# A change to a kernel

A Trainium2 kernel in raw Bass. Each change is traced through the code before it is run; then its result is given, and at the end why.

## The inputs

From the reference program:

~~~python
kernel_name = 'mk_cond_resid_d4_seqx_r2_8cd747'
~~~

The reference program's inputs, by name, type and shape:

~~~text
x: float32 [8, 512, 512]
cond_1024: float32 [8, 512]
mask_Bx1x1xS_ff0: float32 [8, 1, 1, 512]
L0_cond_w_W: float32 [1024, 1024]
L0_cond_w_b: float32 [1024]
L0_cond_wx_W: float32 [512, 512]
L0_cond_wx_b: float32 [512]
L0_cond_wh_W: float32 [512, 512]
L0_cond_wh_b: float32 [512]
L1_cond_Wx: float32 [512, 512]
L1_cond_Wh: float32 [512, 512]
L1_cond_b: float32 [512]
L2_cond_Wx: float32 [512, 512]
L2_cond_Wh: float32 [512, 512]
L2_cond_b: float32 [512]
L3_cond_c_attn_w: float32 [512, 1536]
L3_cond_c_attn_b: float32 [1536]
L3_cond_c_proj_w: float32 [512, 512]
L3_cond_c_proj_b: float32 [512]
L3_cond_uk_w: float32 [512, 512]
L3_cond_uk_b: float32 [512]
L3_cond_uv_w: float32 [512, 512]
L3_cond_uv_b: float32 [512]
~~~

## The kernel

This version passes the check below. Parts that the changes do not touch are left out, as marked.

~~~python
from contextlib import ExitStack
import concourse.bass as bass
from concourse import mybir
F32 = mybir.dt.float32
ALU = mybir.AluOpType
ACT = mybir.ActivationFunctionType
AX = mybir.AxisListType
P = 128
B, T, D = 8, 512, 512
KC = D // P
CH = 16
NCH = T // CH
N = CH * B
G0 = 3 * KC
XW = G0 + KC
SLOTS = 2
LAG12 = [CH + 2, 2 * (CH + 2)]
STEPS = T + LAG12[1]
HR = 2 * CH
XR = 4
TILES = [(b, tc) for tc in range(T // P) for b in range(B)]
# ... lines 22 to 48 left out
HG = 4
HPG = 4
HD = P // HPG
QC = T // P
PER = HG * QC
UNITS = B * PER
EXTRAS = 2
FAR = 32
# ... lines 57 to 60 left out
RING = 3
MASK_STEP = T + 20
EARLY_V = [(0, 0), (0, 1), (0, 2), (1, 1), (1, 2)]
def tail_plan():
    v = [("v", u, c, k) for u, c in EARLY_V for k in range(KC)]
    image = [[("turn", 0, 0), ("turn", 0, 1)], [("turn", 0, 2), ("turn", 0, 3)]]
    image += [[("k", o)] for o in range(KC)]
    image += [[("turn", 1, 0), ("turn", 1, 1)], [("turn", 1, 2), ("turn", 1, 3)]]
    image += [[("image", k)] for k in range(KC)]
    pieces = [[x] for x in v[:8]] + image + [[x] for x in v[8:]]
    plan = {}
    for n in range(T + 1, STEPS):
        plan[n] = pieces.pop(0) if pieces else []
        if n >= T + LAG12[0] and len(layers_of(n)) == 1 and pieces and pieces[0][0][0] != "k":
            plan[n] = plan[n] + (pieces.pop(0) if len(pieces) > STEPS - 1 - n else [])
# ... lines 76 to 81 stand in the diff
        out.append(out[-1] + per_step(n))
    return out
def ring_parts(first):
    slot = first % HR
    head = min(CH, HR - slot)
    return [(0, slot, head)] + ([(head, 0, CH - head)] if head < CH else [])
# ... lines 88 to 91 left out
def columns_of(rows, j):
    return rows.rearrange("p g (q j r) -> p j g q r", q=KC, j=KC)[:, j]
def scan(nc, mem, sems, a):
# ... lines 95 to 103 left out
    tiles = TILES
    last0, last1 = T - CH, T + 2
    def tail_of(n, kind):
        return [x for x in TAIL.get(n, []) if x[0] == kind]
# ... lines 108 to 113 left out
    with nc.Block(no_gpsimd_drain=True) as block:
        @block.sync
        def _(sp):
            def load_tile(i):
                b, tc = tiles[i]
                if i >= XR:
                    sp.wait_ge(s.x_turned, i - XR + 1)
                slot = (i + 1) % XR
                sp.dma_start(mem.xrows[:, slot, :], a["x"][b, tc * P:(tc + 1) * P, :]).then_inc(s.x_in[slot], 16)
            def load_layer(l):
                for dst, src in ((mem.wx[l], a[f"L{l}_Wx"]), (mem.wh12[:, l - 1, :, :], a[f"L{l}_Wh"])):
                    sp.dma_start(dst[:, :, :], src.rearrange("(k p) n -> p k n", p=P)).then_inc(s.layer_in[l - 1], 16)
            for i in range(PRELOADED, len(tiles)):
# ... lines 127 to 130 left out
            sp.wait_ge(s.layer_in[0], 32)
            sp.wait_ge(s.layer_in[1], 32)
            sp.wait_ge(s.x_turned, len(tiles))
            for q, src in enumerate((a["qkv_b"][2 * D:3 * D], a["proj_b"])):
                sp.dma_start(mem.bias_tiles[:, q, :], src.partition_broadcast(P)).then_inc(s.bias_in, 16)
            def load_weights(dst, src, ready):
                sp.dma_start(dst[:, :, :], src.rearrange("(k p) n -> p k n", p=P)).then_inc(ready, 16)
            sp.wait_ge(s.fill_done, nfill[last0])
            load_weights(mem.w_qkv, a["qkv_w"], s.qkv_in)
            sp.wait_ge(s.update_done, T)
# ... lines 141 to 147 stand in the diff
                         allow_slow_non_contiguous=True).then_inc(s.mask_in, 16)
            sp.wait_ge(s.image_made, 1)
            load_weights(mem.w_proj, a["proj_w"], s.proj_in)
            for ready in (s.qkv_in, *s.image_in_rows, s.image_bias_in, s.proj_in):
                sp.wait_ge(ready, 16)
            sp.wait_ge(s.bias_in, 32)
            sp.wait_ge(s.mask_in, 32)
        @block.tensor
        def _(pe):
            def main0(n):
# ... lines 158 to 160 left out
                for k in range(KC):
                    for j in range(KC):
                        mm = pe.matmul(mem.ps0[32 * j:32 * j + B, 0:2 * P],
                                       state[:, k, :], columns_of(mem.wh0[:, k, 0:3:2, :], j),
                                       start=(k == 0), stop=(k == KC - 1))
                mm.then_inc(s.reset_done, 1)
                for k in range(KC):
                    for j in range(KC):
                        mm = pe.matmul(mem.ps0o[32 * j:32 * j + B, 0:P],
                                       state[:, k, :], columns_of(mem.wh0[:, k, 1:2, :], j),
                                       start=(k == 0), stop=(k == KC - 1))
                mm.then_inc(s.update_done, 1)
            def main12(n):
# ... lines 174 to 181 left out
                for k in range(KC):
                    for j in range(KC):
                        mm = pe.matmul(mem.ps12[32 * j:32 * j + B * len(ls), P * l0:P * l1],
# ... lines 185 to 187 left out
                mm.then_inc(s.main12_done, 1)
            def fills(n):
                if n >= 2 and nfill[n - 1]:
                    pe.wait_ge(s.fill_kept, nfill[n - 1])
                for f, (layer, c, g) in enumerate(fills_of(n)):
# ... lines 193 to 197 left out
                    for k in range(KC):
                        rows = stage[layer - 1][:, c % 2, k, :] if layer else mem.first[:, k, :]
                        for j in range(KC):
                            at = g * P + 32 * j
                            mm = pe.matmul(mem.fillps[n % 2][32 * j:32 * (j + 1), f * N:(f + 1) * N],
                                           mem.wx[layer][:, k, at:at + 32], rows,
                                           start=(k == 0), stop=(k == KC - 1))
                    mm.then_inc(s.fill_done, 1)
            def turn_tile(i):
                slot = (i + 1) % XR
                if i < PRELOADED:
                    pe.wait_ge(s.x_early_in, 16 * PRELOADED)
                else:
                    pe.wait_ge(s.x_in[slot], 16 * ((i - PRELOADED) // XR + 1))
                if i >= 3:
                    pe.wait_ge(s.x_kept, i - 2)
                for k in range(KC):
                    mm = pe.transpose(mem.tile_ps[i % 3][:, k * P:(k + 1) * P],
                                      mem.xrows[:, slot, k * P:(k + 1) * P], mem.ident[:, :])
                mm.then_inc(s.x_turned, 1)
            def early_v(u, c, k):
# ... lines 219 to 225 left out
                mm = pe.matmul(mem.vps[q % 2][:, :], X[:, k, u, c * P:(c + 1) * P], mem.w_qkv[:, k, 2 * D:3 * D],
                               start=(k == 0), stop=(k == KC - 1))
                if k == KC - 1:
                    mm.then_inc(s.v_made, 1)
            def turn_image(w, k):
                q = KC * w + k
                pe.wait_ge(s.image_in_rows[w], 16)
                pe.wait_ge(s.x_kept, len(tiles))
                if q >= 2:
                    pe.wait_ge(s.turn_kept, q - 1)
                for o in range(KC):
                    mm = pe.transpose(mem.xps[q % 2][:, o * P:(o + 1) * P],
                                      mem.image_rows[w][:, o, k * P:(k + 1) * P], mem.ident[:, :])
                mm.then_inc(s.turned, 1)
            def image_k(o):
                pe.wait_ge(s.turn_kept, KC)
                for k in range(KC):
                    mm = pe.matmul(mem.kps[:, B * o:B * (o + 1)], mem.image_T[:, k, o * P:(o + 1) * P],
                                   mem.condT[:, k, :], start=(k == 0), stop=(k == KC - 1))
# ... lines 245 to 252 stand in the diff
                for kind, *what in TAIL.get(n, []):
                    if kind == "v":
                        early_v(*what)
                    elif kind == "turn":
                        turn_image(*what)
# ... lines 258 to 272 left out
        def _(act):
# ... lines 274 to 287 left out
            for n in range(STEPS + 1):
                if n and layers_of(n - 1):
                    tanh12(n - 1)
                for i in tiles_of(n - 1):
                    b, tc = tiles[i]
                    act.wait_ge(s.x_turned, i + 1)
# ... lines 294 to 303 left out
                for _, w, k in tail_of(n - 1, "turn"):
# ... lines 305 to 308 left out
                    nc.scalar.copy(mem.image_T[:, k, :], mem.xps[q % 2][:, :]).then_inc(s.turn_kept, 1)
        @block.vector
        def _(dve):
            def pre12(n):
# ... lines 313 to 320 left out
                if len(ls) == 2 and at[0] // CH % 2 == at[1] // CH % 2 and at[0] % CH == at[1] % CH:
                    nc.vector.tensor_tensor(mem.sum12[:, :, :, :], turned[:, :, :, 0:B],
                                            xw12[:, :, at[0] // CH % 2, :, at[0] % CH, :], ALU.add).then_inc(s.pre12, 1)
                    return
                for l in ls:
                    ins = nc.vector.tensor_tensor(mem.sum12[:, l, :, :], turned[:, l, :, 0:B],
                                                  xw12[:, l, at[l] // CH % 2, :, at[l] % CH, :], ALU.add)
                ins.then_inc(s.pre12, 1)
            def keep_fills(n):
                dve.wait_ge(s.fill_done, nfill[n + 1])
                for f, (layer, c, g) in enumerate(fills_of(n)):
                    if layer == 0:
                        at = g if g < 2 * KC else g + KC
                        dst = xw0[:, c % SLOTS, at, :, :]
                        bias = BIAS_AT["w_b"] + g if g < 2 * KC else BIAS_AT["wx_b"] + g - 2 * KC
                    else:
                        dst = xw12[:, layer - 1, c % 2, g, :, :]
                        bias = BIAS_AT[f"b{layer}"] + g
                    ins = nc.vector.tensor_scalar(
# ... lines 340 to 342 left out
            def chunk_sum(layer, c):
# ... lines 344 to 353 left out
                for at, length, states in parts:
                    rows = slice(at, at + length)
                    in_x = X[:, :, :, c * CH + at:c * CH + at + length]
                    if layer < 2:
                        dst = stage[layer][:, c % 2, :, :].rearrange("p k (t b) -> p k t b", b=B)[:, :, rows, :]
                        old = before[:, :, rows, :] if layer else in_x.rearrange("p k b t -> p k t b")
                        ins = nc.vector.tensor_tensor(dst, old, states, ALU.add)
                    else:
                        ins = nc.vector.tensor_tensor(in_x, before[:, :, rows, :].rearrange("p k t b -> p k b t"),
                                                      states.rearrange("p k t b -> p k b t"), ALU.add)
                ins.then_inc(s.chunk_sum, 1)
            def step0(n):
# ... lines 366 to 372 left out
                nc.vector.tensor_tensor(
                    three[:, 0:3:2, :, :],
                    mem.tp0[:, 0:2 * P].rearrange("p (g q c) -> p g q c", g=2, c=32)[:, :, :, 0:B],
                    inputs[:, 0:3:2, :, :], ALU.add).then_inc(s.pre0, 1)
# ... lines 377 to 379 left out
                nc.vector.tensor_tensor(
                    three[:, 1, :, :],
                    mem.tp0[:, 2 * P:3 * P].rearrange("p (q c) -> p q c", c=32)[:, :, 0:B],
                    inputs[:, 1, :, :], ALU.add).then_inc(s.pre0o, 1)
                dve.wait_ge(s.gates0, n + 1)
                nc.vector.tensor_tensor(mem.gated0[:, :, :], mem.gates0[:, 0:KC, :],
                                        mem.pre0[:, 2 * KC:G0, :], ALU.mult).then_inc(s.gated0, 1)
                dve.wait_ge(s.gated0, n + 1)
                nc.vector.tensor_tensor(mem.mem0[:, :, :], mem.gated0[:, :, :],
                                        xw0[:, us, G0:XW, t, :], ALU.add).then_inc(s.memory0, 1)
                dve.wait_ge(s.update0, n + 1)
                nc.vector.tensor_tensor(mem.held0[:, :, :], mem.gates0[:, KC:2 * KC, :],
                                        state, ALU.mult).then_inc(s.held0, 1)
                dve.wait_ge(s.tanh0, n + 1)
                nc.vector.scalar_tensor_tensor(out=mem.fresh0[:, :, :], in0=mem.gates0[:, KC:2 * KC, :],
                                               scalar=1.0, in1=mem.tanh0[:, :, :],
                                               op0=ALU.subtract, op1=ALU.mult).then_inc(s.fresh0, 1)
# ... lines 397 to 402 left out
            for n in range(STEPS + 1):
# ... lines 404 to 415 left out
                for _, u, c, k in tail_of(n - 1, "v"):
                    if k == KC - 1:
# ... lines 418 to 420 left out
                        nc.vector.tensor_tensor(mem.v[:, u, c, :], mem.vps[q % 2][:, :], mem.bias_tiles[:, 0, :],
                                                ALU.add).then_inc(s.v_kept, 1)
                for _, o in tail_of(n - 1, "k"):
                    if o == KC - 1:
                        dve.wait_ge(s.image_k_made, KC)
                        col = BIAS_AT["uk_b"]
# ... lines 427 to 437 stand in the diff
                    nc.vector.memset(mem.neg_later[:, :, QC - 1:QC], HIGHEST)
                    for qc in range(QC - 1):
                        nc.vector.memset(mem.addends[:, TRI[qc]:TRI[qc] + 1], 0.0)
                    masked(nc, mem, s, dve, 0)
                    dve.wait_ge(s.drop_made, 1)
                if MASK_STEP < n <= MASK_STEP + QC:
                    ins = addends(nc, mem, n - MASK_STEP - 1)
                    if n == MASK_STEP + QC:
                        ins.then_inc(s.mask_used, 1)
                if n == MASK_STEP + QC + 1:
                    hidden_extreme(nc, mem, s, dve, 0)
        @block.gpsimd
        def _(pool):
            nc.gpsimd.memset(mem.k_image[:, :, :, :], 0.0).then_inc(s.image_zero, 1)
            nc.gpsimd.memset(mem.drop[:, :], -HIGHEST).then_inc(s.zeroed, 1)
# ... lines 453 to 481 stand in the diff
                    pool.wait_ge(s.head_made, 1)
            pool.wait_ge(s.image_k_kept, 1)
            pool.wait_ge(s.image_zero, 1)
            for g in range(HPG):
                rows = slice(HD * g, HD * (g + 1))
                nc.gpsimd.tensor_copy(mem.k_image[rows, :, :, g], mem.k_column[rows, :, :].rearrange("p h b -> p b h"))
def setup(nc, mem, sems, a):
# ... lines 489 to 491 left out
    loads = [(mem.wx[0][:, :, 0:D], rows_of(a["w_W"][0:D, 0:D])),
             (mem.wx[0][:, :, D:2 * D], rows_of(a["w_W"][0:D, D:2 * D])),
             (mem.wx[0][:, :, 2 * D:3 * D], rows_of(a["wx_W"]))]
    state_loads = [(mem.wh0[:, :, 0:2, :].rearrange("p k g c -> p k (g c)"), rows_of(a["w_W"][D:2 * D, :])),
                   (mem.wh0[:, :, 2, :], rows_of(a["wh_W"]))]
    names = {"w_b": "w_b", "wh_b": "wh_b", "wx_b": "wx_b", "b1": "L1_b", "b2": "L2_b",
             "qkv_b": "qkv_b", "proj_b": "proj_b", "uk_b": "uk_b", "uv_b": "uv_b"}
    with nc.Block(no_gpsimd_drain=True) as block:
        @block.sync
        def _(sp):
            for b in range(B):
                sp.dma_start(mem.xrows[CH * b:CH * (b + 1), 0, :], a["x"][b, 0:CH, :]).then_inc(s.first_in, 16)
            sp.dma_start(mem.cond_rows[0:B, :], a["cond"]).then_inc(s.small_in, 16)
# ... lines 505 to 508 left out
            sp.wait_ge(s.inputs_in[2], 16)
            for i in range(PRELOADED):
                b, tc = TILES[i]
                sp.dma_start(mem.xrows[:, i + 1, :], a["x"][b, tc * P:(tc + 1) * P, :]).then_inc(s.x_early_in, 16)
        @block.scalar
        def _(act):
            for q, (dst, src) in enumerate(loads):
                act.dma_start(dst, src).then_inc(s.inputs_in[q], 16)
            for dst, src in state_loads:
                act.dma_start(dst, src).then_inc(s.weights_in, 16)
            act.wait_ge(s.x_turned, 1)
            nc.scalar.copy(mem.first[:, :, :].rearrange("p k (t b) -> p k b t", b=B),
                           mem.xps[0][:, :].rearrange("p (k b t) -> p k b t", k=KC, b=B)).then_inc(s.copied, 1)
            act.wait_ge(s.weights_in, 16 * len(state_loads))
        @block.gpsimd
        def _(pool):
            nc.gpsimd.memset(mem.ident[:, :], 0.0).then_inc(s.ident, 1)
            pool.wait_ge(s.ident, 1)
            nc.gpsimd.affine_select(out=mem.ident[:, :], in_=mem.ident[:, :], compare_op=ALU.not_equal,
                                    fill=1.0, base=0, pattern=[[-1, P]],
                                    channel_multiplier=1).then_inc(s.ident, 1)
            nc.gpsimd.memset(mem.xw0[:, :, G0 - KC:G0, :, :], 0.0).then_inc(s.zeroed, 1)
        @block.tensor
        def _(pe):
            pe.wait_ge(s.ident, 2)
            pe.wait_ge(s.first_in, 16 * B)
            for k in range(KC):
                mm = pe.transpose(mem.xps[0][:, k * P:(k + 1) * P], mem.xrows[:, 0, k * P:(k + 1) * P], mem.ident[:, :])
            mm.then_inc(s.x_turned, 1)
# ... lines 538 to 545 left out
            for g in range(G0):
# ... lines 547 to 549 left out
                for k in range(KC):
                    for j in range(KC):
                        at = g * P + 32 * j
                        mm = pe.matmul(mem.fillps[g % 2][32 * j:32 * (j + 1), 0:N], mem.wx[0][:, k, at:at + 32],
                                       mem.first[:, k, :], start=(k == 0), stop=(k == KC - 1))
                mm.then_inc(s.fill_done, 1)
        @block.vector
        def _(dve):
# ... lines 558 to 573 left out
            for g in range(G0):
# ... lines 575 to 577 left out
                nc.vector.tensor_scalar(mem.xw0[:, 0, at, :, :],
                                        mem.fillps[g % 2][:, 0:N].rearrange("p (t b) -> p t b", b=B),
                                        mem.biasT[:, bias:bias + 1], None, ALU.add).then_inc(s.fill_kept, 1)
# ... lines 581 to 605 left out
def masked(nc, mem, s, dve, u):
# ... lines 607 to 609 left out
    nc.vector.tensor_scalar(mem.neg_far[:, :], mem.mask_all[:, :], -1.0, -MASK_OUT,
                            ALU.mult, ALU.add).then_inc(s.mask_made, 1)
    nc.vector.tensor_scalar(mem.far_col[:, :], mem.mask_col[:, :], -1.0, -MASK_OUT, ALU.mult, ALU.add)
    dve.wait_ge(s.mask_made, 2 * u + 1)
    for qc in range(QC - 1):
        ins = nc.vector.tensor_reduce(mem.neg_later[:, u % 2, qc:qc + 1], mem.neg_far[:, (qc + 1) * P:T], AX.X, ALU.min)
    ins.then_inc(s.mask_made, 1)
    dve.wait_ge(s.mask_made, 2 * u + 2)
    nc.vector.tensor_scalar(mem.later_max[:, u % 2, :], mem.neg_later[:, u % 2, :], -1.0, None,
                            ALU.mult).then_inc(s.masked_ready, 1)
# ... lines 620 to 634 left out
def attention(nc, mem, sems, a, out):
# ... lines 636 to 643 left out
    def image_of(i):
        return i // QC + 1 if i % QC == 0 and i // QC + 1 < B * HG else None
    def probs_blocks(i):
        u, hg, qc = unit(i)
        return [(g, k) for g in range(HPG) for k in range(qc + 1)]
    def keys_of(qc):
        return slice(0 if qc < QC - 1 else 1, 1 + P * (qc + 1))
    def image_scores(group):
        return mem.image_scores[:, group % 2, :]
    with nc.Block(no_gpsimd_drain=True) as block:
        @block.sync
        def _(sp):
            def load_mask(u):
                if u:
                    sp.wait_ge(s.mask_used, u)
# ... lines 659 to 665 stand in the diff
                for tc in range(QC):
                    if u + 1 < B:
                        sp.wait_ge(s.product_kept, place[u, "proj", tc] + 1)
                    else:
# ... lines 670 to 675 stand in the diff
            def product(u, kind, c):
                n = place[u, kind, c]
                if n:
                    pe.wait_ge(s.product_kept, n)
# ... lines 680 to 689 stand in the diff
                                       mem.w_qkv[:, k, 2 * D:3 * D], start=(k == 0), stop=(k == KC - 1))
                elif kind == "proj":
                    pe.wait_ge(s.weighed_kept, HG * (u + 1))
                    mm = project(bank, u, c, range(HG))
                elif kind == "rows":
                    for k in range(KC):
                        mm = pe.transpose(bank[:, k * P:(k + 1) * P], mem.X[:, k, u, c * P:(c + 1) * P], mem.ident[:, :])
                else:
                    at = (0 if kind == "q" else D) + c * P
                    for k in range(KC):
                        mm = pe.matmul(bank[:, :], mem.w_qkv[:, k, at:at + P], mem.X[:, k, u, :],
                                       start=(k == 0), stop=(k == KC - 1))
                mm.then_inc(s.product_done, 1)
            def project(bank, u, tc, groups):
                for k in groups:
                    mm = pe.matmul(bank[:, :], mem.attnT[u % 2][:, k, tc * P:(tc + 1) * P],
                                   mem.w_proj[:, k, :], start=(k == 0), stop=(k == HG - 1), skip_group_check=True)
                return mm
            def scores(i):
# ... lines 709 to 712 left out
                for g in range(HPG):
                    if i:
                        pe.wait_ge(s.scores_read, HPG * (i - 1) + g + 1)
                    rows = slice(HD * g, HD * (g + 1))
                    pe.matmul(mem.banks[g][:, 0:keys.stop - keys.start], mem.qT[rows, hg % 2, qc * P:(qc + 1) * P],
                              mem.kT[rows, hg % 2, keys], start=True, stop=True).then_inc(s.scores_done, 1)
# ... lines 719 to 723 left out
            def turn(v, first, last):
                u, hg, qc = unit(v)
                blocks = probs_blocks(v)
                for r in range(qc + 2)[first:last]:
# ... lines 728 to 730 left out
                    bank = mem.banks[4 + q % 2]
                    if r <= qc:
                        if r == 0:
                            pe.wait_ge(s.exps_done, HPG * (v + 1))
                        for x, (g, k) in enumerate(blocks[HPG * r:HPG * (r + 1)]):
                            mm = pe.transpose(bank[:, x * P:(x + 1) * P],
                                              mem.probs[qc][:, g, 1 + k * P:1 + (k + 1) * P], mem.ident[:, :])
                    else:
                        pe.wait_ge(s.sums_ready, v + 1)
                        pe.wait_ge(s.extras_in, v + 1)
                        pe.transpose(bank[:, P:2 * P], mem.shares[:, v % RING, :], mem.ident[:, :])
                        mm = pe.transpose(bank[0:EXTRAS * HPG, 0:P], mem.extras[:, v % RING, :], mem.ident[:, :])
                        if image_of(v) is not None:
                            mm = image_products(bank, 2 * P, image_of(v))
                    mm.then_inc(s.turned, 1)
            def weigh(v):
                u, hg, qc = unit(v)
                pe.wait_ge(s.turn_kept, ended[v + 1])
# ... lines 749 to 754 stand in the diff
                for g in range(HPG):
                    at = HD * (HPG * hg + g)
                    pe.matmul(mem.banks[7][HD * g:HD * (g + 1), cols], mem.v_extra[:, u % 2, at:at + HD],
                              mem.probs_extra[:, qc, :], start=True, stop=False, skip_group_check=True)
                for kc in range(qc + 1):
                    for g in range(HPG):
                        at = HD * (HPG * hg + g)
                        x = g * (qc + 1) + kc
                        mm = pe.matmul(mem.banks[7][HD * g:HD * (g + 1), cols], mem.v[:, u % 2, kc, at:at + HD],
                                       mem.probsT[v % 2][:, x * P:(x + 1) * P], start=False, stop=(kc == qc),
                                       skip_group_check=True)
                mm.then_inc(s.weighed, 1)
            product(0, "k", 0)
            product(0, "q", 0)
            image_products(mem.banks[4], 0, 0).then_inc(s.image_made, 1)
            pe.wait_ge(s.image_kept, 1)
            for i in range(UNITS + 3):
# ... lines 772 to 783 left out
                if i >= UNITS and i < UNITS + 2:
                    pe.wait_ge(s.scores_read, HPG * UNITS)
                    for tc in (0, 1) if i == UNITS else (2, 3):
                        project(mem.banks[tc], B - 1, tc, range(HG - 1))
# ... lines 788 to 793 left out
            pe.wait_ge(s.weighed_kept, HG * B)
            for tc in range(QC):
                project(mem.banks[tc], B - 1, tc, [HG - 1]).then_inc(s.projected, 1)
        @block.scalar
        def _(act):
            def exps(i):
                u, hg, qc = unit(i)
                slot = i % RING
# ... lines 802 to 808 stand in the diff
                    nc.scalar.activation(row, row, ACT.Exp, bias=mem.neg_max[:, slot, g:g + 1], scale=-1.0,
                                         accum_out=mem.sums[:, slot, g:g + 1]).then_inc(s.exps_done, 1)
            def keep_turn(v, first, last):
                u, hg, qc = unit(v)
                n = HPG * (qc + 1)
                if first == 0 and v >= 2:
                    act.wait_ge(s.weighed, v - 1)
                for r in range(qc + 2)[first:last]:
                    q = ended[v] + r
                    act.wait_ge(s.turned, q + 1)
                    bank = mem.banks[4 + q % 2]
                    if r <= qc:
                        nc.scalar.copy(mem.probsT[v % 2][:, HPG * r * P:HPG * (r + 1) * P],
                                       bank[:, :]).then_inc(s.turn_kept, 1)
                    else:
                        if qc == 0 and v >= 2 * QC:
                            act.wait_ge(s.weighed_kept, v // QC - 1)
                        rows = slice(FAR * qc, FAR * qc + EXTRAS * HPG)
                        nc.scalar.copy(mem.probs_extra[rows, qc, :], bank[0:EXTRAS * HPG, 0:P])
                        if image_of(v) is not None:
                            nc.scalar.copy(image_scores(image_of(v)),
                                           bank[:, 2 * P:2 * P + HPG]).then_inc(s.image_kept, 1)
                        nc.scalar.copy(mem.shareT[:, v // QC % 2, qc * P:(qc + 1) * P],
                                       bank[:, P:2 * P]).then_inc(s.turn_kept, 1)
            def hidden_exps(u):
# ... lines 834 to 839 left out
                for qc in range(QC - 1):
                    ins = nc.scalar.activation(mem.hidden_col[:, qc, qc + 1:QC], mem.far_col[:, qc + 1:QC], ACT.Exp,
                                               bias=mem.neg_later[:, u % 2, qc:qc + 1], scale=-1.0)
                ins.then_inc(s.hidden_exp, 1)
            hidden_exps(0)
            act.wait_ge(s.image_made, 1)
            nc.scalar.copy(image_scores(0), mem.banks[4][:, 0:HPG]).then_inc(s.image_kept, 1)
            for i in range(UNITS + 2):
# ... lines 848 to 853 left out
                if i % PER == 9 and i // PER + 1 < B:
                    hidden_exps(i // PER + 1)
        @block.vector
        def _(dve):
            def keep(u, kind, c):
                n = place[u, kind, c]
                dve.wait_ge(s.product_done, n + 1)
                bank = mem.banks[6]
                if kind == "k":
                    col = BIAS_AT["qkv_b"] + HG + c
                    nc.vector.tensor_copy(mem.kT[:, c % 2, 0:1], mem.k_column[:, c, u:u + 1])
                    ins = nc.vector.tensor_scalar(mem.kT[:, c % 2, 1:1 + T], bank[:, :], mem.biasT[:, col:col + 1],
                                                  None, ALU.add)
                elif kind == "q":
                    ins = nc.vector.tensor_scalar(mem.qT[:, c % 2, :], bank[:, :], -HD ** -0.5,
                                                  mem.q_bias[:, c:c + 1], ALU.mult, ALU.add)
# ... lines 870 to 878 stand in the diff
                else:
                    ins = add_rows(u, c, bank)
                ins.then_inc(s.product_kept, 1)
            def rows_at(u, tc):
                return mem.X[:, :, u, tc * P:(tc + 1) * P]
            def add_rows(u, tc, bank):
                dve.wait_ge(s.product_kept, place[u, "rows", tc] + 1)
                return nc.vector.tensor_tensor(rows_at(u, tc), bank[:, :].rearrange("p (k c) -> p k c", k=KC),
                                               rows_at(u, tc), ALU.add)
            def scores_of(i):
                u, hg, qc = unit(i)
                n = P * (qc + 1)
                slot = i % RING
                if i >= RING:
                    dve.wait_ge(s.turned, ended[i - RING + 1])
                    dve.wait_ge(s.exps_done, HPG * (i - RING + 1))
                keys = keys_of(qc)
                m = keys.stop - keys.start
                for g in range(HPG):
                    dve.wait_ge(s.scores_done, HPG * i + g + 1)
                    nc.vector.tensor_tensor_reduce(
                        out=mem.probs[qc][:, g, keys], in0=mem.banks[g][:, 0:m],
                        in1=mem.addends[:, TRI[qc]:TRI[qc] + m], scale=1.0, scalar=HIGHEST,
                        op0=ALU.add, op1=ALU.min,
                        accum_out=mem.minima[:, slot, g:g + 1]).then_inc(s.scores_read, 1)
                dve.wait_ge(s.scores_read, HPG * (i + 1))
                if qc < QC - 1:
                    nc.vector.tensor_scalar(mem.neg_max[:, slot, :], mem.minima[:, slot, :],
                                            mem.neg_hidden[:, u % 2, qc:qc + 1], None, ALU.min)
                else:
                    dve.wait_ge(s.image_kept, i // QC + 1)
                    nc.vector.scalar_tensor_tensor(out=mem.neg_max[:, slot, :], in0=mem.minima[:, slot, :],
                                                   scalar=mem.neg_hidden[:, u % 2, qc:qc + 1],
                                                   in1=image_scores(i // QC), op0=ALU.min, op1=ALU.min)
                diag = mem.probs[qc][:, :, 1 + qc * P:1 + n]
                nc.vector.tensor_tensor(diag, diag, mem.replacing[:, qc, :].unsqueeze(1).to_broadcast([P, HPG, P]),
                                        ALU.min).then_inc(s.minima_ready, 1)
            def sums_of(i):
# ... lines 917 to 923 stand in the diff
                nc.vector.reciprocal(mem.shares[:, slot, :].rearrange("p (g c) -> p g c", g=HPG),
                                     mem.sums[:, slot, :].unsqueeze(2).to_broadcast([P, HPG, HD])).then_inc(s.sums_ready, 1)
# ... lines 926 to 932 stand in the diff
            keep(0, "q", 0)
            hidden_weights(0)
            for i in range(UNITS + 3):
                u, l = i // PER, i % PER
# ... lines 937 to 942 left out
                if i >= 6 and i % QC == 2:
                    hg = i // QC - 1
                    dve.wait_ge(s.weighed, i - 2)
                    dve.wait_ge(s.turn_kept, ended[i - 2])
                    nc.vector.tensor_tensor(mem.attnT[hg // HG % 2][:, hg % HG, :], mem.banks[7][:, :],
                                            mem.shareT[:, hg % 2, :], ALU.mult).then_inc(s.weighed_kept, 1)
                if u + 1 < B:
# ... lines 950 to 953 left out
                    if l >= 12:
                        ins = addends(nc, mem, l - 12)
                        if l == 15:
                            ins.then_inc(s.mask_used, 1)
# ... lines 958 to 962 left out
        def _(pool):
            def image_in(i):
                u, hg, qc = unit(i)
                pool.wait_ge(s.image_kept, i // QC + 1)
                nc.gpsimd.tensor_copy(mem.probs[qc][:, :, 0], image_scores(i // QC)).then_inc(s.image_in, 1)
# ... lines 968 to 974 stand in the diff
                if i:
                    extras_in(i - 1)
class Signals:
    def __init__(self, sem):
        self.all = []
        def new(name):
            self.all.append(sem(name))
            return self.all[-1]
# ... lines 983 to 989 left out
        self.zeroed = new("zeroed")
        self.ident = new("ident")
        self.x_turned = new("x_turned")
# ... lines 993 to 1018 left out
        self.image_bias_in = new("image_bias_in")
# ... lines 1020 to 1026 left out
        self.layer_in = [new(f"layer{l}_in") for l in (1, 2)]
        self.turned = new("turned")
        self.turn_kept = new("turn_kept")
        self.image_made = new("image_made")
        self.image_zero = new("image_zero")
# ... lines 1032 to 1038 stand in the diff
        self.scores_done = new("scores_done")
        self.scores_read = new("scores_read")
        self.minima_ready = new("minima_ready")
        self.exps_done = new("exps_done")
        self.sums_full = new("sums_full")
        self.sums_ready = new("sums_ready")
        self.weighed = new("weighed")
# ... lines 1046 to 1059 left out
def build(nc, a, out):
    mem = Mem()
    with ExitStack() as ctx:
        def sb(stack, name, shape):
            return stack.enter_context(nc.sbuf_tensor(name, shape, F32))
        def bank(name):
# ... lines 1066 to 1069 left out
        mem.sem_range = range(nums[0], nums[sems.once])
        banks = [bank(f"bank{q}") for q in range(8)]
        mem.ps0, mem.ps12, mem.ps0o = banks[0:3]
        mem.fillps = banks[4:6]
        mem.xps = banks[6:8]
        mem.tile_ps = [banks[6], banks[7], banks[3]]
        mem.X = sb(ctx, "X", [P, KC, B, T])
        mem.ident = sb(ctx, "ident", [P, P])
        mem.biasT = sb(ctx, "biasT", [P, NBIAS])
        mem.condT = sb(ctx, "condT", [P, KC, B])
        mem.banks = banks
        mem.w_qkv = sb(ctx, "w_qkv", [P, KC, 3 * D])
        mem.wh0 = sb(ctx, "wh0", [P, KC, G0 // KC, D])
        parts = mem.wh0[:, :, :, :].rearrange("p k g c -> p (k g c)").rearrange("p (s k n) -> p s k n", s=3, k=KC)
        mem.w_proj, *mem.attnT = (parts[:, q, :, :] for q in range(3))
        mem.image_T, mem.image_rows = mem.w_proj, mem.attnT
        mem.v = sb(ctx, "v", [P, 2, QC, D])
        mem.xw0 = mem.v[:, :, :, :].rearrange("p u k d -> p (u k d)").rearrange("p (s g t b) -> p s g t b", s=SLOTS, g=XW, t=CH)
# ... lines 1088 to 1099 stand in the diff
        stage0 = sums[:, :].rearrange("p (s k n) -> p s k n", s=2, k=KC)
        mem.neg_far = sums[:, 0:T]
        mem.replacing = sums[:, T:2 * T].rearrange("p (k c) -> p k c", k=QC)
        wx1 = sb(ctx, "wx1", [P, KC * D])
        mem.addends = wx1[:, 0:TRI[-1]]
        mem.mask_all = wx1[:, TRI[-1]:TRI[-1] + T]
        at = TRI[-1] + T
        mem.mask_col, mem.far_col, mem.neg_inside = (wx1[:, at + QC * q:at + QC * (q + 1)] for q in range(3))
        at += 3 * QC
        mem.neg_later, mem.later_max, mem.neg_hidden, mem.tail_sum = (
            wx1[:, at + 2 * QC * q:at + 2 * QC * (q + 1)].rearrange("p (u k) -> p u k", u=2) for q in range(4))
        at += 8 * QC
        mem.hidden_col = wx1[:, at:at + (QC - 1) * QC].rearrange("p (q k) -> p q k", q=QC - 1)
        at += (QC - 1) * QC
        mem.image_scores = wx1[:, at:at + 2 * HPG].rearrange("p (x g) -> p x g", x=2)
        at += 2 * HPG
        mem.sums = wx1[:, at:at + RING * HPG].rearrange("p (x g) -> p x g", x=RING)
        mem.drop = sb(ctx, "drop", [P, P])
        mem.k_image = sb(ctx, "k_image", [P, B, HG, HPG])
        mem.k_column = sb(ctx, "k_column", [P, HG, B])
        mem.q_bias = sb(ctx, "q_bias", [P, HG])
        mem.vps = [banks[3], banks[0]]
        mem.kps = banks[2]
# ... lines 1123 to 1146 left out
        mem.qT = sb(ctx, "qT", [P, 2, T])
        mem.kT = sb(ctx, "kT", [P, 2, 1 + T])
        mem.probs = [sb(ctx, f"probs{qc}", [P, HPG, 1 + P * (qc + 1)]) for qc in range(QC)]
        mem.probsT = [sb(ctx, f"probsT{q}", [P, HPG * P * (3 + q)]) for q in range(2)]
        mem.extras = sb(ctx, "extras", [P, RING, HPG * EXTRAS])
        mem.shares = sb(ctx, "shares", [P, RING, P])
        mem.shareT = sb(ctx, "shareT", [P, 2, T])
        mem.v_extra = sb(ctx, "v_extra", [P, 2, D])
        mem.minima = sb(ctx, "minima", [P, RING, HPG])
        mem.neg_max = sb(ctx, "neg_max", [P, RING, HPG])
# ... lines 1157 to 1180 left out
~~~

## The check

Each version is built for the chip and then run in the instruction-level simulator with its race detector on. The run must end, and the outputs must be finite and agree with the reference within bounds. A version can fail by a data race, a semaphore race, a deadlock, NaN or inf, wrong values, a read of memory that it has not written, or a refusal by the build. The simulator fills memory that was never written with NaN and refuses most reads of bytes that still belong to an earlier tile.

## Change 1, to the kernel above

~~~diff
--- before.py
+++ after.py
@@ -76,6 +76,7 @@
     assert not pieces
     return plan
 TAIL = tail_plan()
+IMAGE_KEPT = 1 + max(n for n in TAIL if ("image", KC - 1) in TAIL[n])
 def counts(per_step):
     out = [0]
     for n in range(STEPS + 1):
@@ -141,7 +142,7 @@
             load_weights(mem.image_rows[0], a["uk_w"], s.image_in_rows[0])
             load_weights(mem.image_rows[1], a["uv_w"], s.image_in_rows[1])
             sp.wait_ge(s.chunk_sum, summed[0, NCH - 1])
-            sp.dma_start(mem.v_rows[:, :], a["uv_b"].partition_broadcast(B)).then_inc(s.image_bias_in, 16)
+            sp.dma_start(mem.v_rows[:, :], a["uv_b"].partition_broadcast(P)).then_inc(s.image_bias_in, 16)
             sp.wait_ge(s.fill_done, nfill[last1])
             sp.dma_start(mem.mask_all[:, :], a["mask"][0, :].partition_broadcast(P)).then_inc(s.mask_in, 16)
             sp.dma_start(mem.mask_col[:, :], a["mask"][0, :].rearrange("(k p) -> p k", p=P),
@@ -245,8 +246,9 @@
                 mm.then_inc(s.image_k_made, 1)
             def image_v(k):
                 pe.wait_ge(s.turn_kept, 2 * KC)
-                mm = pe.matmul(mem.xps[0][0:B, :], mem.condT[:, k, :], mem.image_T[:, k, :],
-                               start=(k == 0), stop=(k == KC - 1))
+                for q in range(QC):
+                    mm = pe.matmul(mem.xps[0][FAR * q:FAR * q + B, :], mem.condT[:, k, :], mem.image_T[:, k, :],
+                                   start=(k == 0), stop=(k == KC - 1))
                 if k == KC - 1:
                     mm.then_inc(s.image_made, 1)
             def tail(n):
@@ -427,11 +429,12 @@
                         nc.vector.tensor_tensor(mem.k_column[:, :, :], mem.kps[:, 0:HG * B].rearrange("p (h b) -> p h b", b=B),
                                                 mem.biasT[:, col:col + HG].unsqueeze(2).to_broadcast([P, HG, B]),
                                                 ALU.add).then_inc(s.image_k_kept, 1)
-                for _, k in tail_of(n - 1, "image"):
-                    if k == KC - 1:
-                        dve.wait_ge(s.image_made, 1)
-                        dve.wait_ge(s.image_bias_in, 16)
-                        nc.vector.tensor_tensor(mem.v_rows[0:B, :], mem.xps[0][0:B, :], mem.v_rows[0:B, :], ALU.add)
+                q = n - IMAGE_KEPT
+                if 0 <= q < QC:
+                    dve.wait_ge(s.image_made, 1)
+                    dve.wait_ge(s.image_bias_in, 16)
+                    rows = slice(FAR * q, FAR * q + B)
+                    nc.vector.tensor_tensor(mem.v_rows[rows, :], mem.xps[0][rows, :], mem.v_rows[rows, :], ALU.add)
                 if n == MASK_STEP:
                     dve.wait_ge(s.fill_done, nfill[last1])
                     nc.vector.memset(mem.tail_sum[:, :, :], 0.0)
@@ -453,29 +456,17 @@
             pool.wait_ge(s.zeroed, 1)
             nc.gpsimd.affine_select(out=mem.drop[:, :], in_=mem.drop[:, :], compare_op=ALU.is_ge, fill=FAR_UP, base=0,
                                     pattern=[[-1, P]], channel_multiplier=1).then_inc(s.drop_made, 1)
-            pool.wait_ge(s.x_turned, len(tiles))
-            nc.gpsimd.memset(mem.pick[:, :, :], 0.0).then_inc(s.zeroed, 1)
-            pool.wait_ge(s.zeroed, 2)
-            for q in range(QC):
-                ins = nc.gpsimd.memset(mem.pick[:, :, FAR * q + 1:FAR * q + EXTRAS * HPG:EXTRAS], 1.0)
-            ins.then_inc(s.picked, 1)
-            pool.wait_ge(s.picked, 1)
-            nc.gpsimd.affine_select(out=mem.pick[:, :, :], in_=mem.pick[:, :, :], compare_op=ALU.is_ge, fill=0.0, base=0,
-                                    pattern=[[-1, B], [0, P]], channel_multiplier=1).then_inc(s.picked, 1)
-            pool.wait_ge(s.picked, 2)
-            nc.gpsimd.affine_select(out=mem.pick[:, :, :], in_=mem.pick[:, :, :], compare_op=ALU.is_ge, fill=0.0, base=0,
-                                    pattern=[[1, B], [0, P]], channel_multiplier=-1).then_inc(s.picked, 1)
             pool.wait_ge(s.fill_done, nfill[last0])
             nc.gpsimd.memset(mem.probs_extra[:, :, :], 0.0)
             pool.wait_ge(s.chunk_sum, summed[0, NCH - 1])
             nc.gpsimd.memset(mem.hidden_w[:, :, :], 0.0)
             nc.gpsimd.memset(mem.head_block[:, :], 1.0).then_inc(s.zeroed, 1)
-            pool.wait_ge(s.zeroed, 3)
+            pool.wait_ge(s.zeroed, 2)
             for sign in (1, -1):
                 for q in range(QC):
                     rows = mem.head_block[FAR * q:FAR * (q + 1), :].rearrange("p (g c) -> p g c", g=HPG)
                     ins = nc.gpsimd.affine_select(out=rows, in_=rows, compare_op=ALU.is_ge, fill=0.0,
-                                                  base=1 if sign > 0 else 0, pattern=[[2 * sign, HPG], [0, HD]],
+                                                  base=0, pattern=[[sign, HPG], [0, HD]],
                                                   channel_multiplier=-sign)
                 ins.then_inc(s.head_made, 1)
                 if sign > 0:
@@ -659,7 +650,18 @@
                 sp.dma_start(mem.mask_all[:, :], a["mask"][u, :].partition_broadcast(P)).then_inc(s.mask_in, 16)
                 sp.dma_start(mem.mask_col[:, :], a["mask"][u, :].rearrange("(k p) -> p k", p=P),
                              allow_slow_non_contiguous=True).then_inc(s.mask_in, 16)
+            def load_image_rows(u):
+                if u >= 2:
+                    sp.wait_ge(s.weighed, PER * (u - 1))
+                for g in range(HPG):
+                    dst = mem.v_extra[HPG + g:HPG + g + FAR * (QC - 1) + 1:FAR, u % 2, :].rearrange("p (h x) -> p h x", h=HG)
+                    src = mem.v_rows[u:u + FAR * (QC - 1) + 1:FAR, :].rearrange("p (h x) -> p h x", h=HG)
+                    sp.dma_start(dst[:, :, HD * g:HD * (g + 1)],
+                                 src[:, :, HD * g:HD * (g + 1)]).then_inc(s.image_rows_in[u % 2], 16)
             load_mask(1)
+            sp.wait_ge(s.extra_zero, 1)
+            load_image_rows(0)
+            load_image_rows(1)
             for u in range(B):
                 if u + 2 < B:
                     load_mask(u + 2)
@@ -670,6 +672,8 @@
                         sp.wait_ge(s.out_rows, tc + 1)
                     sp.dma_start(out[u, tc * P:(tc + 1) * P, :].rearrange("t (k c) -> t k c", k=KC),
                                  mem.X[:, :, u, tc * P:(tc + 1) * P]).then_inc(s.out_sent, 16)
+                if u + 2 < B:
+                    load_image_rows(u + 2)
             sp.wait_ge(s.out_sent, 16 * QC * B)
         @block.tensor
         def _(pe):
@@ -680,10 +684,9 @@
                 bank = mem.banks[6]
                 if kind == "hidden":
                     pe.wait_ge(s.hidden_ready, u + 1)
-                    pe.matmul(bank[:, :], mem.pick[:, u, :], mem.v_rows[:, :], start=True, stop=False)
                     for kc in range(1, QC):
                         mm = pe.matmul(bank[:, :], mem.hidden_w[:, kc - 1, :], mem.v[:, u % 2, kc, :],
-                                       start=False, stop=(kc == QC - 1))
+                                       start=(kc == 1), stop=(kc == QC - 1))
                 elif kind == "v":
                     for k in range(KC):
                         mm = pe.matmul(bank[:, :], mem.X[:, k, u, c * P:(c + 1) * P],
@@ -749,6 +752,7 @@
                 if qc == 0:
                     if v % PER == 0:
                         pe.wait_ge(s.product_kept, place[u, "hidden", 0] + 1)
+                        pe.wait_ge(s.image_rows_in[u % 2], 16 * HPG * (u // 2 + 1))
                     if v:
                         pe.wait_ge(s.weighed_kept, v // QC)
                 cols = slice(qc * P, (qc + 1) * P)
@@ -802,7 +806,7 @@
                 act.wait_ge(s.minima_ready, i + 1)
                 if qc == QC - 1:
                     act.wait_ge(s.image_in, i // QC + 1)
-                nc.scalar.activation(mem.extras[:, slot, 0:EXTRAS * HPG:EXTRAS], mem.neg_max[:, slot, :], ACT.Exp,
+                nc.scalar.activation(mem.extras[:, slot, 0:HPG], mem.neg_max[:, slot, :], ACT.Exp,
                                      bias=mem.later_max[:, u % 2, qc:qc + 1])
                 for g in range(HPG):
                     row = mem.probs[qc][:, g, :]
@@ -870,9 +874,12 @@
                 elif kind == "v":
                     ins = nc.vector.tensor_tensor(mem.v[:, u % 2, c, :], bank[:, :], mem.bias_tiles[:, 0, :], ALU.add)
                 elif kind == "hidden":
-                    ins = nc.vector.tensor_tensor(mem.v_extra[:, u % 2, :].rearrange("p (h c) -> p h c", h=HG),
-                                                  bank[:, :].rearrange("p (h c) -> p h c", h=HG),
-                                                  mem.head_block[:, :].unsqueeze(1).to_broadcast([P, HG, P]), ALU.mult)
+                    dve.wait_ge(s.image_rows_in[u % 2], 16 * HPG * (u // 2 + 1))
+                    for q in range(QC - 1):
+                        rows = slice(FAR * q, FAR * q + HPG)
+                        ins = nc.vector.tensor_tensor(mem.v_extra[rows, u % 2, :].rearrange("p (h c) -> p h c", h=HG),
+                                                      bank[rows, :].rearrange("p (h c) -> p h c", h=HG),
+                                                      mem.head_block[rows, :].unsqueeze(1).to_broadcast([HPG, HG, P]), ALU.mult)
                 elif kind == "rows":
                     ins = nc.vector.tensor_tensor(rows_at(u, c), bank[:, :].rearrange("p (k c) -> p k c", k=KC),
                                                   mem.bias_tiles[:, 1, :].rearrange("p (k c) -> p k c", k=KC), ALU.add)
@@ -917,7 +924,7 @@
                 u, hg, qc = unit(i)
                 slot = i % RING
                 dve.wait_ge(s.exps_done, HPG * (i + 1))
-                nc.vector.scalar_tensor_tensor(out=mem.sums[:, slot, :], in0=mem.extras[:, slot, 0:EXTRAS * HPG:EXTRAS],
+                nc.vector.scalar_tensor_tensor(out=mem.sums[:, slot, :], in0=mem.extras[:, slot, 0:HPG],
                                                scalar=mem.tail_sum[:, u % 2, qc:qc + 1], in1=mem.sums[:, slot, :],
                                                op0=ALU.mult, op1=ALU.add).then_inc(s.sums_full, 1)
                 dve.wait_ge(s.sums_full, i + 1)
@@ -926,7 +933,7 @@
             def hidden_weights(u):
                 dve.wait_ge(s.hidden_exp, u + 1)
                 for qc in range(QC - 1):
-                    dst = mem.hidden_w[:, qc:QC - 1, FAR * qc:FAR * qc + EXTRAS * HPG:EXTRAS]
+                    dst = mem.hidden_w[:, qc:QC - 1, FAR * qc:FAR * qc + HPG]
                     ins = nc.vector.tensor_copy(dst, mem.hidden_col[:, qc, qc + 1:QC].unsqueeze(2).to_broadcast([P, QC - 1 - qc, HPG]))
                 ins.then_inc(s.hidden_ready, 1)
             keep(0, "k", 0)
@@ -968,7 +975,8 @@
             def extras_in(i):
                 u, hg, qc = unit(i)
                 pool.wait_ge(s.exps_done, HPG * (i + 1))
-                nc.gpsimd.tensor_copy(mem.extras[:, i % RING, 1:EXTRAS * HPG:EXTRAS], mem.probs[qc][:, :, 0]).then_inc(s.extras_in, 1)
+                nc.gpsimd.tensor_copy(mem.extras[:, i % RING, HPG:EXTRAS * HPG], mem.probs[qc][:, :, 0]).then_inc(s.extras_in, 1)
+            nc.gpsimd.memset(mem.v_extra[:, :, :], 0.0).then_inc(s.extra_zero, 1)
             for i in range(UNITS + 1):
                 if i < UNITS and i % QC == QC - 1:
                     image_in(i)
@@ -1032,7 +1040,8 @@
         self.image_kept = new("image_kept")
         self.image_in = new("image_in")
         self.extras_in = new("extras_in")
-        self.picked = new("picked")
+        self.extra_zero = new("extra_zero")
+        self.image_rows_in = [new(f"image_rows_in{q}") for q in range(2)]
         self.hidden_ready = new("hidden_ready")
         self.product_done = new("product_done")
         self.product_kept = new("product_kept")
@@ -1088,12 +1097,11 @@
         rows = sb(ctx, "rows", [P, XR, D])
         mem.xrows = rows
         mem.bias_tiles = rows[:, 0:2, :]
-        mem.pick = rows[0:B, 2:4, :].rearrange("p a d -> p (a d)").rearrange("p (b c) -> p b c", b=B)
         mem.probs_extra = sb(ctx, "probs_extra", [P, QC, P])
         mem.first = mem.probs_extra
         states = sb(ctx, "states", [P, SLOTS * KC * CH * B])
         mem.h0 = states[:, :].rearrange("p (s k t b) -> p s k t b", s=SLOTS, k=KC, t=CH)
-        mem.v_rows = states[0:B, 0:D]
+        mem.v_rows = states[:, 0:D]
         mem.hidden_w = states[:, D:D + (QC - 1) * P].rearrange("p (k c) -> p k c", k=QC - 1)
         mem.head_block = states[:, D + (QC - 1) * P:D + QC * P]
         sums = sb(ctx, "sums0", [P, 2 * KC * N])
~~~

### Trace

1. Hunks in order.
- `IMAGE_KEPT` is a new constant from `TAIL`.
- The `uv_b` broadcast now goes to P partitions of `v_rows`.
- `image_v` writes four quadrants of `xps[0]` (bank 6).
- DVE adds the bias over four steps, one quadrant each.
- Pool loses the `pick` block and its `x_turned` wait; the `zeroed` wait drops from 3 to 2; the `head_block` selects change.
- SP gains `load_image_rows`, an `extra_zero` wait and `image_rows_in[u % 2]` increments.
- The hidden product drops its `pick` matmul.
- `weigh` gains a wait.
- `extras` columns are regrouped (ACT, DVE, Pool).
- DVE hidden keep writes 4 rows in each of three quadrants.
- `hidden_w` columns change.
- Pool zeroes `v_extra`.
- Semaphores: `picked` goes, `extra_zero` and two `image_rows_in` come.
- `v_rows` is 128 partitions of `states[:, 0:512]`.

2. Does `IMAGE_KEPT` leave room for four steps? Pieces number 20 v + 12 image = 32, from n=513. At n=530, 14 pieces remain after the pop against STEPS-1-n = 17, so no step doubles up. The image pieces are indices 16 to 19, so ("image", 3) is at n=532 and `IMAGE_KEPT` is 533. The q steps are n=533 to 536; DVE loops to 548. All four run.

3. Four-quadrant `image_v`: for each k, outputs are partitions 0:8, 32:40, 64:72, 96:104 of bank 6, with start at k=0 for each. Could one start clear another group's bits? The Trainium skill's PSUM page gives the zero region as bank × written quadrants and calls groups in different quadrants independent. The increment sits on the last matmul (k=3, q=3), and matmuls complete in order. Bank 6 was last read by the ACT turn copies, closed by `pe.wait_ge(s.turn_kept, 2 * KC)`. Later v pieces use banks 3 and 0, so the DVE reads at 533 to 536 meet no PE write in bank 6.

4. `v_rows` over 128 partitions: does the larger DMA overwrite live state? The columns are slot 0 of `h0` on every partition. The queue has already passed `update_done` T and `chunk_sum` at `summed[0, NCH - 1]`. Layer 0's accesses use the same columns on all partitions, so those waits cover the new rows as well as rows 0:8. `hidden_w` is columns 512:896 and `head_block` 896:1024, disjoint. Each DVE add reads PSUM and SBUF in one quadrant, after both waits.

5. Pool counts. In scan the `zeroed` increments are the drop memset (1) and `head_block` (2), so wait 2 is met exactly by both. The `pick` memory was in `rows`; the removed `x_turned` wait protected that alone. The `probs_extra` memset keeps its `fill_done` wait, and `states` its `chunk_sum` wait.
`head_block` selects: sign=1 keeps g-p >= 0, sign=-1 keeps p-g >= 0. Only p == g survives in each quadrant, p from 0 to 3. The old pair kept p in {2g, 2g+1}, so the new form fits the regrouped rows.

6. Layout of extras. ACT writes columns 0:4 (hidden mass), Pool 4:8 (image probability). After the transpose, `probs_extra` rows 32qc+g and 32qc+4+g hold them. In `v_extra`, hidden rows 32q+g are masked to head g. Image rows come by DMA: for g=2, destination partitions 6, 38, 70, 102; source for u=7 is 7, 39, 71, 103; columns h*128+64 to h*128+96. `weigh` reads at 32*(4hg+g) = 128hg+32g, the same columns. Row 96+g is not written by DVE; it stays zero from the memset, and `hidden_w` had no column there. For qc=3 the hidden weight is exp of about -HIGHEST, so a zero row is harmless. `sums_of` reads columns 0:4, the same hidden values as before. The values agree.

7. Hidden product: kc = 1, 2, 3 with start at kc=1, so the bank is overwritten first. `hidden_w` was zeroed in scan; the first copy for qc=0 fills kc slots 0:3 at columns 0:4, the last for qc=2 fills slot 2 at 64:68. Every output row is finite.

8. First use of `v_extra`: the Pool memset increments `extra_zero`; SP waits for it before `load_image_rows(0)` and (1). DVE waits 64 on `image_rows_in[0]` before its first write, and PE waits for both `product_kept` and that semaphore. Rows 8:32 are thus written, and ordered before the read. DVE rows 0:4 and DMA rows 4:8 are disjoint.

9. Does SP read `v_rows` before the DVE adds finish? The adds are in the scan block and the DMA is in the attention block. The scan DVE adds carry no increment. SP's first image DMA follows the block end; the interior of that boundary is not printed, but the kernel's phases pass unsignalled data over it, such as the last Pool `k_image` copies. DVE has 12 further steps after n=536, which by themselves do not order SP.

10. Reuse, u=2: SP waits `weighed` 16, all of u=0's weighs, so buffer 0 is free. Semaphore `image_rows_in[0]` goes 64 to 128; the wait for u=2 is 16*4*2 = 128. Could u=2's increments satisfy u=0's wait of 64? PE passed that wait before weigh(0), and that weigh also needed the DVE hidden keep, itself behind its own wait. Closed. u=7: wait 64*4 = 256 on index 1 after loads 1, 3, 5, 7. The last load is made at SP iteration 5. Exact.

11. Deadlock question: DVE's keep of hidden(u) waits for a DMA that SP issues after `place[u-2, "proj", 3]`. If that projection came after hidden(u) in product order, DVE would block itself. `place` is built in lines left out. Printed facts: u-2's last `attnT` part is kept at l=2 of window u-1, so proj can follow there; `hidden_exps` for u is issued by ACT at l=9, and `hidden_weights` depends on it, so hidden(u) cannot precede that. This leaves l=3 to 9 for the projections first. The exact order is not shown; nothing printed puts a projection after hidden. SP's other wait in between, `mask_used` for `load_mask(u)`, is met at l=15 of window u-2, earlier. The `weighed` 16(u-1) wait is implied by the same kept parts.

12. Legality. DVE slices start at 0, 32, 64, 96 with matching quadrants; only one input is PSUM. The DMA steps partitions in dim 0 alone, with 128-byte contiguous runs. The column tiles start at 32j. Space does not grow.

13. Weighing: values, first writes, semaphore totals and bank use close. The riskiest new access is the image-row DMA into a reused `v_extra` half, closed by `sp.wait_ge(s.weighed, PER * (u - 1))`. The remaining doubt is the unprinted order of proj and hidden in `place`, where a cycle would be a hang. The forecast is that the version passes.

Verdict before the run: it passes the check (chance of passing: 77 in 100).

### Result

The version passed the check.

## Why change 1 passed

A near version failed with a data race:

~~~text
RaceCondition: Single-core race (core 0)
WRITE(v_extra) without proper synchronization with prior op WRITE(v_extra) that updates image_rows_in0 to 16, but this WRITE only waited on image_rows_in0 >= 0. The prior op is SDMA packets on HWDGE queue of SP (qSPDynamicHW) engines 0,1,2,3 (#65 on engine 0).
The two writes touch different bytes of one aligned 4-byte SBUF block, which the hardware read-modify-writes as a unit.
[cut]
~~~

From that version to this one:

~~~diff
--- before.py
+++ after.py
@@ -875,5 +875,5 @@
                     ins = nc.vector.tensor_tensor(mem.v[:, u % 2, c, :], bank[:, :], mem.bias_tiles[:, 0, :], ALU.add)
                 elif kind == "hidden":
-                    dve.wait_ge(s.extra_zero, 1)
+                    dve.wait_ge(s.image_rows_in[u % 2], 16 * HPG * (u // 2 + 1))
                     for q in range(QC - 1):
                         rows = slice(FAR * q, FAR * q + HPG)
~~~

The easiest break is the first use of `v_extra`, where SP's DMAs and DVE's hidden keep both write one buffer half. For g=0 the DMA fills partitions 4, 36, 68 and 100; DVE writes rows 0:4, 32:36 and 64:68. `dve.wait_ge(s.image_rows_in[u % 2], 16 * HPG * (u // 2 + 1))` makes DVE wait for 64, all four DMAs, when u=0.

The near version had `dve.wait_ge(s.extra_zero, 1)` in that place. It orders DVE after Pool's memset but not after the DMAs. The message names exactly that gap: one `v_extra` write takes `image_rows_in0` to 16, while the other waited only for 0. The repair changes only DVE's wait before its masked product, so that product is the second writer.

The deciding rule comes from the message: the checker counts a compute engine's write and a DMA's write to different bytes of one aligned 4-byte SBUF block as a conflict when neither is ordered after the other. Its "one aligned 4-byte SBUF block" does not fit the printed slices, which are whole fp32 elements on different partitions. The Trainium skill's DMA page speaks of read-modify-write for transfers under 512 B, and these runs are 128 B, but it does not say that partitions share a unit. Harm on a chip from the near version is not run.

For reuse, `sp.wait_ge(s.weighed, PER * (u - 1))` holds the DMA behind the earlier readers, and PE has its own wait on `image_rows_in`.

The trace in hindsight. The forecast was right. Step 8 decided the nearest risk: it cites DVE's wait for 64, but rests on "DVE rows 0:4 and DMA rows 4:8 are disjoint", which is true and does not satisfy the checker. Step 13 ranked the reused half as riskiest; the near run failed at the first use instead. Recounted: `IMAGE_KEPT` 533, adds at 533 to 536, 12 steps after, waits 64, 128 and 256. Step 9 leaned on an unprinted block boundary, and step 11 on the unprinted order in `place`. The pass settles both for the checker: no race on `v_rows` and no cycle through hidden and proj. It settles neither for the chip.

To carry over. When a DMA and a compute engine write different bytes of what the checker takes as one aligned 4-byte SBUF block, check that one waits for the other's full semaphore count or is otherwise ordered after it, even if the row slices are disjoint. A wait on the shared memset does not order them.
